# A change to a kernel

A Trainium2 kernel in Tile for eight cores. Each change is traced through the code before it is run; then its result is given, and at the end why.

## The inputs

From the reference program:

~~~python
kernel_name = 'mk_xattn_seq_d2_seqx_r4_41b850'
~~~

The reference program's inputs, by name, type and shape, before any split over the cores:

~~~text
x: bfloat16 [8, 512, 256]
ctx_1024: bfloat16 [8, 1024, 256]
L0_xattn_W_qkv: bfloat16 [768, 256]
L0_xattn_b_qkv: bfloat16 [768]
L0_xattn_W_o: bfloat16 [256, 256]
L0_xattn_b_o: bfloat16 [256]
L0_xattn_ln_gamma: bfloat16 [256]
L0_xattn_ln_beta: bfloat16 [256]
L1_xattn_Wq: bfloat16 [256, 256]
L1_xattn_bq: bfloat16 [256]
L1_xattn_Wk: bfloat16 [256, 256]
L1_xattn_bk: bfloat16 [256]
L1_xattn_Wv: bfloat16 [256, 256]
L1_xattn_bv: bfloat16 [256]
L1_xattn_Wo: bfloat16 [256, 256]
L1_xattn_bo: bfloat16 [256]
L1_xattn_ln_gamma: bfloat16 [256]
L1_xattn_ln_beta: bfloat16 [256]
~~~

## The kernel

This version passes the check below.

~~~python
import concourse.bass as bass
from concourse import mybir
BF = mybir.dt.bfloat16
F32 = mybir.dt.float32
I32 = mybir.dt.int32
ALU = mybir.AluOpType
ACTF = mybir.ActivationFunctionType
AX = mybir.AxisListType
ET = mybir.EngineType
ALL8 = ("core_a", "core_b", "hbm")
GROUPS = [list(range(8))]
def input_shard_spec():
    return {"x": (ALL8, None, None), "ctx_1024": (ALL8, None, None)}
def kernel(tc, ins, outs):
    from contextlib import ExitStack
    import struct
    nc = tc.nc
    P = 128
    NQT, NKT, QB = 4, 8, 256
    two_ones = struct.unpack("<f", struct.pack("<I", 0x3F803F80))[0]
    V, A, G, T, S = nc.vector, nc.scalar, nc.gpsimd, nc.tensor, nc.sync
    with ExitStack() as es:
        const = es.enter_context(tc.tile_pool(name="const", bufs=1))
        work = es.enter_context(tc.tile_pool(name="work", bufs=2))
        pp = es.enter_context(tc.tile_pool(name="pp", bufs=7))
        es.enter_context(tc.manual_schedule(engines={ET.PE, ET.Activation, ET.DVE, ET.SP}))
        ct = lambda shape, dt, name: const.tile(shape, dt, name=name)
        wt = lambda shape, dt, name: work.tile(shape, dt, name=name, tag=name)
        wqkv = [ct([P, 2, 256], BF, f"wqkv{i}") for i in range(3)]
        wsrc = ins["L0_xattn_W_qkv"][:, :].rearrange("(t p) c -> p t c", p=P)
        ctx = [ct([P, 4, 256], BF, f"ctx{i}") for i in range(2)]
        csrc = ins["ctx_1024"][0, :, :].rearrange("(p t) c -> p t c", p=P)
        xs = [ct([P, 2, 256], BF, f"xs{i}") for i in range(2)]
        xsrc = ins["x"][0, :, :].rearrange("(p t) c -> p t c", p=P)
        bqkv = ins["L0_xattn_b_qkv"]
        csplit = lambda ap: ap.rearrange("(c p) -> c p", p=P)
        brow0 = ct([6, P], BF, "brow0")
        S.dma_start(out=ctx[0][:], in_=csrc[:, 0:4, :])
        A.dma_start(out=wqkv[1][:], in_=wsrc[:, 2:4, :])
        S.dma_start(out=xs[0][:], in_=xsrc[:, 0:2, :])
        A.dma_start(out=wqkv[0][:], in_=wsrc[:, 0:2, :])
        S.dma_start(out=brow0[:], in_=csplit(bqkv[:]))
        A.dma_start(out=ctx[1][:], in_=csrc[:, 4:8, :])
        S.dma_start(out=wqkv[2][:], in_=wsrc[:, 4:6, :])
        A.preload_act_table_set("natural_log_exp_and_others")
        S.dma_start(out=xs[1][:], in_=xsrc[:, 2:4, :])
        u32 = lambda ap: ap.bitcast(F32)
        ident = ct([P, P], BF, "ident")
        G.memset(u32(ident[:]), two_ones)
        G.affine_select(out=ident[:], in_=ident[:], compare_op=ALU.is_equal, fill=0.0, base=0,
                        pattern=[[-1, P]], channel_multiplier=1)
        wqT = [ct([P, 2, 2, 2, 4, 2, 16], BF, f"wqT{l}") for l in range(2)]
        V.memset(u32(wqT[0][:].rearrange("p c a e j f d -> p (c a e j f d)")), 0.0)
        vaug = [[ct([P, 2, 16, 32], BF, f"vaug{l}_{k}") for k in range(NKT // 2)] for l in range(2)]
        for k in range(NKT // 2):
            G.memset(u32(vaug[0][k][:].rearrange("p k h e -> p (k h) e"))[:, :, 8:16], two_ones)
        brow1 = ct([10, P], BF, "brow1")
        for k, n in enumerate(("bq", "bk", "ln_gamma", "ln_beta", "bv")):
            G.dma_start(out=brow1[2 * k:2 * k + 2, :], in_=csplit(ins["L1_xattn_" + n][:]))
        wo = [ct([P, 2, 256], BF, f"wo{l}") for l in range(2)]
        S.dma_start(out=wo[0][:], in_=ins["L0_xattn_W_o"][:, :].rearrange("(t p) c -> p t c", p=P))
        w1 = {"Wo": wo[1]}
        for n in ("Wk", "Wv", "Wq"):
            w1[n] = ct([P, 2, 256], BF, "w1" + n)
        for n in ("Wk", "Wv", "Wq", "Wo"):
            S.dma_start(out=w1[n][:], in_=ins["L1_xattn_" + n][:, :].rearrange("(t p) c -> p t c", p=P))
        bc = {}
        for n, key in (("bo0", "L0_xattn_b_o"), ("g0", "L0_xattn_ln_gamma"), ("b0", "L0_xattn_ln_beta"), ("bo1", "L1_xattn_bo")):
            bc[n] = ct([P, 256], BF, "bc_" + n)
            S.dma_start(out=bc[n][:], in_=ins[key][:].partition_broadcast(P))
        ones = ct([P, P], F32, "ones")
        G.memset(ones[:], 1.0)
        G.memset(u32(wqT[1][:].rearrange("p c a e j f d -> p (c a e j f d)")), 0.0)
        wop = [ct([P, 2, 4, 4, 32], BF, f"wop{l}") for l in range(2)]
        for l in range(2):
            G.memset(u32(wop[l][:].rearrange("p o g j e -> p (o g j e)")), 0.0)
        for k in range(NKT // 2):
            G.memset(u32(vaug[1][k][:].rearrange("p k h e -> p (k h) e"))[:, :, 8:16], two_ones)
        bT0 = ct([P, 6], F32, "bT0")
        bT1 = ct([P, 10], F32, "bT1")
        qb = [ct([P, 2, 2], F32, f"qb{l}") for l in range(2)]
        emask = ct([P, 2], F32, "emask")
        def bias_cols(l, alloc=None):
            src, n, dst = ((brow0, 6, bT0), (brow1, 10, bT1))[l]
            ps = (alloc or mtile)(n, BF)
            T.transpose(ps[:], src[:], ident[0:n, 0:n])
            V.tensor_copy(dst[:], ps[:])
            V.tensor_tensor(qb[l][:], dst[:, 0:2].unsqueeze(2).to_broadcast([P, 2, 2]),
                            emask[:].unsqueeze(1).to_broadcast([P, 2, 2]), ALU.mult)
        def copy(out, in_, eng):
            A.copy(out, in_) if eng is A else eng.tensor_copy(out, in_)
        ctxT = [ct([P, 2, 512], BF, f"ctxT{i}") for i in range(2)]
        xT = [ct([P, 2, QB], BF, f"xT{i}") for i in range(2)]
        kT = [[ct([P, 1024], BF, f"kT{l}_{a}") for a in range(2)] for l in range(2)]
        qT = [[[ct([P, 2, QB], BF, f"qT{l}_{b}_{a}") for a in range(2)] for b in range(2)] for l in range(2)]
        turn, main = [0], {}
        def on(bank, n, dt):
            return (bank if dt == F32 else bank.bitcast(dt))[:, 0:n]
        def mtile(n, dt):
            turn[0] ^= 1
            return on(main["misc"][turn[0]][:], n, dt)
        def bank(ap):
            return lambda n, dt: on(ap, n, dt)
        def t_ctx(i, c, eng, alloc=mtile):
            ps = alloc(512, BF)
            for k in range(4):
                T.transpose(ps[:, k * P:(k + 1) * P], ctx[i][:, k, c * P:(c + 1) * P], ident[:])
            copy(ctxT[i][:, c, :], ps[:], eng)
        def t_x(i, eng, alloc=mtile):
            ps = alloc(512, BF)
            for c in range(2):
                for k in range(2):
                    T.transpose(ps[:, (2 * c + k) * P:(2 * c + k + 1) * P], xs[i][:, k, c * P:(c + 1) * P], ident[:])
            copy(xT[i][:].rearrange("p c q -> p (c q)"), ps[:], eng)
        def t_w(src, dst, eng, alloc=mtile):
            ps = alloc(512, BF)
            for c in range(2):
                for o in range(2):
                    T.transpose(ps[:, (2 * c + o) * P:(2 * c + o + 1) * P], src[:, o, c * P:(c + 1) * P], ident[:])
            copy(dst[:].rearrange("p c o -> p (c o)"), ps[:], eng)
        def t_wq(src, dst, engs, halves=(0, 1), alloc=mtile):
            n = len(halves)
            ps = alloc(256 * n, BF)
            for c in range(2):
                for k, o in enumerate(halves):
                    T.transpose(ps[:, (n * c + k) * P:(n * c + k + 1) * P], src[:, o, c * P:(c + 1) * P], ident[:])
            v = ps[:].rearrange("p (c n j e d) -> p c n j e d", c=2, n=n, j=4, e=2)
            for e in range(2):
                for k, o in enumerate(halves):
                    copy(dst[:, :, o, e, :, e, :], v[:, :, k, :, e, :], engs[e])
        def t_wh(src, dst, o, eng, alloc=mtile):
            ps = alloc(256, BF)
            for c in range(2):
                T.transpose(ps[:, c * P:(c + 1) * P], src[:, o, c * P:(c + 1) * P], ident[:])
            copy(dst[:, :, o * P:(o + 1) * P], ps[:].rearrange("p (c o) -> p c o", c=2), eng)
        def evac(out, ps, scale, b, eng):
            if eng is A:
                A.activation(out, ps, ACTF.Identity, bias=b, scale=(1.0 if scale is None else scale))
            elif scale is None:
                V.tensor_scalar(out, ps, b, None, ALU.add)
            else:
                V.tensor_scalar(out, ps, scale, b, ALU.mult, ALU.add)
        def proj_k(l, a, lo, n, w, scale, eng, alloc=mtile):
            ps = alloc(n, F32)
            h, r = lo // 512, lo % 512
            for c in range(2):
                T.matmul(ps[:], w[:, c, a * P:(a + 1) * P], ctxT[h][:, c, r:r + n], start=(c == 0), stop=(c == 1))
            evac(kT[l][a][:, lo:lo + n], ps[:], scale, (bT0, bT1)[l][:, 2 + a:3 + a], eng)
        def q_mm(l, a, e, srcT, ps):
            for c in range(2):
                T.matmul(ps, wqT[l][:, c, a, e].rearrange("p j f d -> p (j f d)"), srcT[:, c, :], start=(c == 0), stop=(c == 1))
        def proj_q1(l, b, a, e, srcT, scale, eng, alloc=mtile):
            ps = alloc(QB, F32)
            q_mm(l, a, e, srcT, ps[:])
            evac(qT[l][b][a][:, e, :], ps[:], scale, qb[l][:, a, e:e + 1], eng)
        def proj_q(l, b, a, srcT, scale, alloc=mtile):
            ps = alloc(2 * QB, F32)
            for e in range(2):
                q_mm(l, a, e, srcT, ps[:, e * QB:(e + 1) * QB])
            v = ps[:].rearrange("p (e q) -> p e q", e=2)
            bias = qb[l][:, a, :].unsqueeze(2).to_broadcast([P, 2, QB])
            if scale is None:
                V.tensor_tensor(qT[l][b][a][:], v, bias, ALU.add)
            else:
                V.scalar_tensor_tensor(qT[l][b][a][:], v, scale, bias, ALU.mult, ALU.add)
        def proj_v(l, kp, w, scale, eng, alloc=mtile):
            ps = alloc(512, F32)
            for kk in range(2):
                kt = 2 * kp + kk
                for c in range(2):
                    T.matmul(ps[:, kk * 256:(kk + 1) * 256], ctxT[kt // 4][:, c, (kt % 4) * P:(kt % 4 + 1) * P], w[:, c, :], start=(c == 0), stop=(c == 1))
            o = vaug[l][kp][:, :, :, 0:16]
            v = ps[:].rearrange("p (k h d) -> p k h d", k=2, d=16)
            if scale is None:
                copy(o, v, eng)
            else:
                V.tensor_scalar(o, v, scale, None, ALU.mult)
        plain = [(g, kp) for g in range(4) for kp in range(4)]
        first = [(g, kp) for h in range(2) for g in range(2) for kp in (2 * h, 2 * h + 1)] + plain[8:]
        units = [(l, b, g, kp, j) for l in range(2) for b in range(2) for g, kp in (plain if l or b else first) for j in range(4)]
        pvord = list(range(0, 8)) + list(range(16, 24)) + list(range(8, 16)) + list(range(24, len(units)))
        steps, p0 = [], 0
        while p0 < len(units):
            n = min(2 if len(steps) % 2 else 3, len(units) - p0)
            steps.append(list(range(p0, p0 + n)))
            p0 += n
        onT, where = {}, {}
        def scores(s):
            st = main["st2"] if s % 2 else main["st3"]
            for kk in range(2):
                for i, u in enumerate(steps[s]):
                    l, b, g, kp, j = units[u]
                    kt = kp * 2 + kk
                    T.matmul(st[:, i, kk * QB:(kk + 1) * QB], kT[l][g // 2][32 * j:32 * j + 32, kt * P:(kt + 1) * P],
                             qT[l][b][g // 2][32 * j:32 * j + 32, g % 2, :], start=True, stop=True)
        def expo(s):
            n = len(steps[s])
            st = main["st2"] if s % 2 else main["st3"]
            pt = pp.tile([P, n, 512], BF, name=f"pt{s % 2}", tag=f"pt{s % 2}")
            A.activation(pt[:], st[:, 0:n], ACTF.Exp, scale=0.25)
            for i, u in enumerate(steps[s]):
                where[u] = (pt, i)
        def norm(l, b, g):
            a = main["acc"][:, 0:QB]
            t1 = wt([P, QB // 32, 32], F32, "t1")
            V.transpose(t1[:].rearrange("p b e -> p (b e)"), a)
            rec = wt([P, QB // 32, 1], F32, "rec")
            V.reciprocal(rec[:], t1[:, :, 16:17])
            t2 = wt([P, QB // 32, 32], BF, "t2")
            V.tensor_tensor(t2[:], t1[:], rec[:].to_broadcast([P, QB // 32, 32]), ALU.mult)
            V.transpose(onT[(l, b)][:, g, :], t2[:].rearrange("p b e -> p (b e)"))
        def pv(us):
            l, b, g = units[us[0]][:3]
            if (l, b) not in onT:
                onT[(l, b)] = ct([P, 4, QB], BF, f"onT{l}_{b}")
            for kk in range(2):
                for u in us:
                    kp, j = units[u][3:]
                    pt, i = where[u]
                    h = (g // 2) * 8 + 2 * j + g % 2
                    T.matmul(main["acc"][32 * j:32 * j + 32, 0:QB], vaug[l][kp][:, kk, h, :], pt[:, i, kk * QB:(kk + 1) * QB],
                             start=(kp == 0 and kk == 0), stop=(kp == 3 and kk == 1))
            if units[us[-1]][3:] == (3, 3):
                norm(l, b, g)
        def out_proj(o, w, alloc=mtile):
            ps = alloc(512, F32)
            for t in range(2):
                for g in range(4):
                    T.matmul(ps[:, t * 256:(t + 1) * 256], o[:, g, t * P:(t + 1) * P], w[:, g, :], start=(g == 0), stop=(g == 3))
            return ps
        woT = [ct([P, 4, 256], BF, f"woT{l}") for l in range(2)]
        woTp = [ct([P, 2, 256], BF, f"woTp{l}") for l in range(2)]
        bof = [ct([P, 256], F32, f"bof{l}") for l in range(2)]
        def wo_pad(l, src):
            for o in range(2):
                for a in range(2):
                    G.tensor_copy(wop[l][:, o, 2 * a:2 * a + 2, :, 0:16].rearrange("p e j d -> p j e d"),
                                  src[:, o, a * P:(a + 1) * P].rearrange("p (j e d) -> p j e d", e=2, d=16))
        def t_wo(l, eng):
            ps = mtile(1024, BF)
            for g in range(4):
                for o in range(2):
                    T.transpose(ps[:, (2 * g + o) * P:(2 * g + o + 1) * P], wop[l][:, o, g].rearrange("p j e -> p (j e)"), ident[:])
            copy(woT[l][:].rearrange("p g o -> p (g o)"), ps[:], eng)
        bvl = [ct([P, 2, P], BF, f"bvl{l}") for l in range(2)]
        def bo_fold(l, scale, bcast):
            ps = mtile(256, F32)
            for c in range(2):
                V.tensor_copy(bvl[l][:, c, :], (bT0[:, 4 + c:5 + c], bT1[:, 8 + c:9 + c])[l].to_broadcast([P, P]))
            for c in range(2):
                T.matmul(ps[:], bvl[l][:, c, :], woTp[l][:, c, :], start=(c == 0), stop=(c == 1))
            if scale is None:
                V.tensor_tensor(bof[l][:], ps[:], bcast[:], ALU.add)
            else:
                V.scalar_tensor_tensor(bof[l][:], ps[:], scale, bcast[:], ALU.mult, ALU.add)
        xb0 = [ct([P, 2, 256], F32, f"xb0_{b}") for b in range(2)]
        xb1 = [ct([P, 2, 256], F32, f"xb1_{b}") for b in range(2)]
        gam, tern = {}, {}
        QN = ("Wk", "Wv", "Wq", "Wo")
        part, gm = ct([P, 4], F32, "part"), ct([P, 4], F32, "gm")
        thr = ct([P, 2, 4], F32, "thr")
        def quant_sum(i):
            V.tensor_reduce(part[:, i:i + 1], w1[QN[i]][:].rearrange("p t c -> p (t c)"), AX.X, ALU.add, apply_absolute_value=True)
        def quant_thr():
            ps = mtile(4, F32)
            T.matmul(ps[:], ones[:], part[:], start=True, stop=True)
            V.tensor_scalar(gm[:], ps[:], 1.0 / 65536, None, ALU.mult)
            V.tensor_scalar(thr[:, 0, :], gm[:], 1e-5, 0.5, ALU.add, ALU.mult)
            V.tensor_scalar(thr[:, 1, :], gm[:], 1e-5, -0.5, ALU.add, ALU.mult)
            for i, n in enumerate(QN):
                gam[n] = gm[:, i:i + 1]
        def quant(i):
            n = QN[i]
            lt = wt([P, 2, 256], BF, "lt")
            V.tensor_scalar(lt[:], w1[n][:], thr[:, 1, i:i + 1], None, ALU.is_lt)
            tr = ct([P, 2, 256], BF, "tern" + n)
            fl = lambda t: t[:].rearrange("p t c -> p (t c)")
            V.scalar_tensor_tensor(fl(tr), fl(w1[n]), thr[:, 0, i:i + 1], fl(lt), ALU.is_gt, ALU.subtract)
            tern[n] = tr
        def rstd(var, name):
            v = wt([P, 2, 1], F32, name + "v")
            V.tensor_scalar(v[:], var, 1e-5, None, ALU.add)
            y = wt([P, 2, 1], F32, name + "y")
            V.tensor_scalar(y[:].bitcast(I32), v[:].bitcast(I32), -0.5, float(0x5F3759DF), ALU.mult, ALU.add)
            for _ in range(3):
                a = wt([P, 2, 1], F32, name + "a")
                V.tensor_tensor(a[:], y[:], y[:], ALU.mult)
                V.tensor_tensor(a[:], a[:], v[:], ALU.mult)
                V.tensor_scalar(a[:], a[:], -0.5, 1.5, ALU.mult, ALU.add)
                y2 = wt([P, 2, 1], F32, name + "z")
                V.tensor_tensor(y2[:], y[:], a[:], ALU.mult)
                y = y2
            return y
        mid = {}
        def mid0(b):
            ps = out_proj(onT[(0, b)], woT[0])
            z = wt([P, 2, 256], F32, "z")
            mv = wt([P, 2, 2], F32, "mv")
            V.tensor_tensor(z[:].rearrange("p t c -> p (t c)"), ps[:], xb0[b][:].rearrange("p t c -> p (t c)"), ALU.add)
            for tt in range(2):
                st = wt([P, 6], F32, "st6")
                V.bn_stats(st[:], z[:, tt, :])
                V.bn_aggr(mv[:, tt, :], st[:])
            mid[b] = z, mv
        def mid1(b):
            z, mv = mid[b]
            r0 = rstd(mv[:, :, 1:2], "r0")
            mid[b] = z, mv, r0, wt([P, 2, 256], F32, "x1"), wt([P, 2, 2], F32, "mv1")
        def mid1x(b, tt):
            z, mv, r0, x1, mv1 = mid[b]
            V.tensor_scalar(x1[:, tt, :], z[:, tt, :], mv[:, tt, 0:1], r0[:, tt, :], ALU.subtract, ALU.mult)
            V.tensor_tensor(x1[:, tt, :], x1[:, tt, :], bc["g0"][:], ALU.mult)
            V.tensor_tensor(x1[:, tt, :], x1[:, tt, :], bc["b0"][:], ALU.add)
            st = wt([P, 6], F32, "st7")
            V.bn_stats(st[:], x1[:, tt, :])
            V.bn_aggr(mv1[:, tt, :], st[:])
            G.tensor_tensor(xb1[b][:, tt, :], x1[:, tt, :], bof[1][:], ALU.add)
        def mid1n(b):
            z, mv, r0, x1, mv1 = mid[b]
            r1 = rstd(mv1[:, :, 1:2], "r1")
            xn = wt([P, 2, 256], BF, "xn")
            for tt in range(2):
                V.tensor_scalar(xn[:, tt, :], x1[:, tt, :], mv1[:, tt, 0:1], r1[:, tt, :], ALU.subtract, ALU.mult)
            mid[b] = xn
        def mid2(b):
            xn = mid[b]
            xnT = wt([P, 2, QB], BF, "xnT")
            ps = mtile(2 * QB, BF)
            for c in range(2):
                for tt in range(2):
                    T.transpose(ps[:, (2 * c + tt) * P:(2 * c + tt + 1) * P], xn[:, tt, c * P:(c + 1) * P], ident[:])
            for c in range(2):
                V.tensor_scalar(xnT[:, c, :], ps[:, c * QB:(c + 1) * QB], bT1[:, 4 + c:5 + c], bT1[:, 6 + c:7 + c], ALU.mult, ALU.add)
            mid[b] = xnT
        outv = outs[0][:, :, :].rearrange("r (p t) c -> p r t c", p=P)
        def finish(b):
            y = ct([P, 512], BF, f"y{b}")
            ps = out_proj(onT[(1, b)], woT[1])
            V.scalar_tensor_tensor(y[:], ps[:], gam["Wo"], xb1[b][:].rearrange("p t c -> p (t c)"), ALU.mult, ALU.add)
            every = ct([P, 8, 512], BF, f"every{b}")
            with tc.collective(replica_groups=GROUPS, shared_outs=[every[:]], sems=1) as cc:
                (recv,) = cc.sems
                cc.remote_dma_broadcast_einops(every[:], y[:], remote_sem=recv, repeat="R p f -> S p R f")
                cc.wait_inc(recv, 16, acquire=[every[:]])
            for r0 in range(0, 8, 4):
                S.dma_start(out=outv[:, r0:r0 + 4, b * 2:b * 2 + 2, :],
                            in_=every[:, r0:r0 + 4, :].rearrange("p r (t c) -> p r t c", c=256))
        wkT = [ct([P, 2, 256], BF, f"wkT{l}") for l in range(2)]
        wvT = [ct([P, 2, 256], BF, f"wvT{l}") for l in range(2)]
        V.tensor_reduce(emask[:], ident[:].rearrange("p (j e d) -> p e j d", j=4, e=2), AX.XY, ALU.add)
        with tc.tile_pool(name="pro", bufs=1, space=bass.MemoryType.PSUM) as pro:
            pb = [pro.tile([P, 512], F32, name=f"pb{i}") for i in range(8)]
            on_ = lambda i: bank(pb[i][:])
            t_ctx(0, 0, V, on_(0))
            t_ctx(0, 1, A, on_(1))
            t_wh(wqkv[1], wkT[0], 0, V, on_(6))
            t_x(0, A, on_(2))
            t_wq(wqkv[0], wqT[0], [V, V], (0,), on_(7))
            bias_cols(0, on_(5))
            proj_k(0, 0, 0, 256, wkT[0], None, V, on_(3))
            proj_q1(0, 0, 0, 0, xT[0], None, A, on_(4))
            proj_k(0, 0, 256, 256, wkT[0], None, A, on_(6))
            proj_q1(0, 0, 0, 1, xT[0], None, V, on_(7))
            t_wh(wqkv[1], wkT[0], 1, V, on_(5))
        psum = es.enter_context(tc.tile_pool(name="psum", bufs=1, space=bass.MemoryType.PSUM, reuse_waits="tile"))
        main["st3"] = psum.tile([P, 3, 512], F32, name="st3")
        main["st2"] = psum.tile([P, 2, 512], F32, name="st2")
        main["acc"] = psum.tile([P, 512], F32, name="accb")
        main["misc"] = [psum.tile([P, 512], F32, name=f"misc{i}") for i in range(2)]
        scores(0)
        scores(1)
        t_wq(wqkv[0], wqT[0], [V, V], (1,))
        F = lambda f, *a: (lambda: f(*a))
        v0 = lambda kp: F(proj_v, 0, kp, wvT[0], None, V)
        k0 = lambda a, h: F(proj_k, 0, a, 512 * h, 512, wkT[0], None, V)
        q0 = lambda b, a: F(proj_q, 0, b, a, xT[b], None)
        k1 = lambda a, h: (lambda: proj_k(1, a, 512 * h, 512, wkT[1], gam["Wk"], V))
        v1 = lambda kp: (lambda: proj_v(1, kp, wvT[1], gam["Wv"], V))
        q1 = lambda b, a: (lambda: proj_q(1, b, a, mid[b], gam["Wq"]))
        pvq = []
        for i in range(0, len(pvord), 5):
            for u in pvord[i:i + 5]:
                if pvq and pvq[-1][0] == i and units[pvq[-1][1][0]][:3] == units[u][:3]:
                    pvq[-1][1].append(u)
                else:
                    pvq.append((i, [u]))
        behind = [False]
        def pv_next():
            i, us = pvq[0]
            if all(u in where for u in us):
                pvq.pop(0)
                pv(us)
                behind[0] = bool(pvq) and pvq[0][0] == i
        def xb():
            bo_fold(0, None, bc["bo0"])
            for t in range(NQT):
                G.tensor_tensor(xb0[t // 2][:, t % 2, :], xs[t // 2][:, t % 2, :], bof[0][:], ALU.add)
        wo_pad(0, wo[0])
        bg = {
            0: [F(t_ctx, 1, 0, V), F(t_ctx, 1, 1, V)],
            1: [k0(0, 1)],
            2: [F(t_w, wqkv[2], wvT[0], V)],
            3: [v0(0)],
            4: [v0(1)],
            5: [pv_next, v0(2)],
            6: [v0(3)],
            7: [pv_next, k0(1, 0)],
            8: [q0(0, 1)],
            9: [pv_next, k0(1, 1)],
            10: [pv_next],
            11: [pv_next, F(t_x, 1, V)],
            12: [pv_next, q0(1, 0)],
        }
        def at(m, *fs):
            bg.setdefault(m, []).extend(fs)
        def sums(*ks):
            for k in ks:
                quant_sum(k)
        for s in range(13, 110, 2):
            at(s, pv_next)
        def bo1():
            t_w(tern["Wo"], woTp[1], V)
            bo_fold(1, gam["Wo"][:], bc["bo1"])
        tw = lambda n, dst: (lambda: t_w(tern[n], dst, V))
        for k, fs in enumerate([
            [F(bias_cols, 1)], [q0(1, 1), F(sums, 0)], [F(t_w, wo[0], woTp[0], V), F(sums, 1)], [F(t_wo, 0, V)], [F(sums, 2, 3)], [xb],
            [quant_thr], [F(quant, 0)], [F(quant, 1)], [tw("Wk", wkT[1]), F(quant, 3), lambda: wo_pad(1, tern["Wo"])], [tw("Wv", wvT[1])], [F(quant, 2)], [k1(0, 0)],
            [lambda: t_w(tern["Wo"], woTp[1], V)], [F(mid0, 0)], [F(mid1, 0)], [lambda: t_wq(tern["Wq"], wqT[1], [V, V])],
            [lambda: bo_fold(1, gam["Wo"], bc["bo1"]), F(mid1x, 0, 0)], [k1(0, 1)], [F(mid1x, 0, 1)], [v1(0)], [F(mid1n, 0)], [v1(1)], [F(mid2, 0)], [F(t_wo, 1, V)],
            [q1(0, 0)], [v1(2)], [v1(3)], [k1(1, 0)], [k1(1, 1)], [q1(0, 1)]]):
            at(13 + k, *fs)
        at(54, F(mid0, 1))
        at(55, F(mid1, 1))
        at(57, F(mid1x, 1, 0))
        at(59, F(mid1x, 1, 1))
        at(61, F(mid1n, 1))
        at(63, F(mid2, 1))
        at(65, q1(1, 0))
        at(67, q1(1, 1))
        at(80, F(finish, 0))
        ns = len(steps)
        for s in range(ns):
            expo(s)
            if s + 2 < ns:
                scores(s + 2)
            if behind[0]:
                pv_next()
            for f in bg.get(s, []):
                f()
        while pvq:
            pv_next()
        finish(1)
~~~

## The check

Each version is built for the chip and then run in the instruction-level simulator with its race detector on. The run must end, and the outputs must be finite and agree with the reference within bounds. A version can fail by a data race, a semaphore race, a deadlock, NaN or inf, wrong values, a read of memory that it has not written, or a refusal by the build. The simulator fills memory that was never written with NaN and refuses most reads of bytes that still belong to an earlier tile. Tile gives a tile its slot at its first write; tiles of one tag take their slots in the order in which the code first writes them, while other ready work may be reordered; a deadlock over slots is found when the kernel is built. The race detector takes semaphore waits and drains, with what follows from them, as order. Queue order serves between TensorE's matmuls and transposes, except in the row-tile case below; on another engine it does not order a compute instruction's write after an earlier compute instruction's read, whatever the distance. It also counts as data races, when nothing orders them, two engines on one PSUM bank and 32-partition quadrant, reads included; two matmuls from different row tiles of one tiling mode into one bank and quadrant; and two Pool instructions in which different Q7 cores both read or both write the same 16 partitions, the cores being counted from each operand's start partition. A wait on an engine's compute instruction covers its earlier compute instructions. Most reads of SBUF or PSUM bytes last written under another tensor's name are refused, padding included.

## Change 1, to the kernel above

~~~diff
--- before.py
+++ after.py
@@ -243,10 +243,11 @@
                     T.transpose(ps[:, (2 * g + o) * P:(2 * g + o + 1) * P], wop[l][:, o, g].rearrange("p j e -> p (j e)"), ident[:])
             copy(woT[l][:].rearrange("p g o -> p (g o)"), ps[:], eng)
         bvl = [ct([P, 2, P], BF, f"bvl{l}") for l in range(2)]
+        def bv_lhs(l):
+            for c in range(2):
+                V.tensor_copy(bvl[l][:, c, :], (bT0[:, 4 + c:5 + c], bT1[:, 8 + c:9 + c])[l].to_broadcast([P, P]))
         def bo_fold(l, scale, bcast):
             ps = mtile(256, F32)
-            for c in range(2):
-                V.tensor_copy(bvl[l][:, c, :], (bT0[:, 4 + c:5 + c], bT1[:, 8 + c:9 + c])[l].to_broadcast([P, P]))
             for c in range(2):
                 T.matmul(ps[:], bvl[l][:, c, :], woTp[l][:, c, :], start=(c == 0), stop=(c == 1))
             if scale is None:
@@ -278,19 +279,9 @@
             V.scalar_tensor_tensor(fl(tr), fl(w1[n]), thr[:, 0, i:i + 1], fl(lt), ALU.is_gt, ALU.subtract)
             tern[n] = tr
         def rstd(var, name):
-            v = wt([P, 2, 1], F32, name + "v")
-            V.tensor_scalar(v[:], var, 1e-5, None, ALU.add)
-            y = wt([P, 2, 1], F32, name + "y")
-            V.tensor_scalar(y[:].bitcast(I32), v[:].bitcast(I32), -0.5, float(0x5F3759DF), ALU.mult, ALU.add)
-            for _ in range(3):
-                a = wt([P, 2, 1], F32, name + "a")
-                V.tensor_tensor(a[:], y[:], y[:], ALU.mult)
-                V.tensor_tensor(a[:], a[:], v[:], ALU.mult)
-                V.tensor_scalar(a[:], a[:], -0.5, 1.5, ALU.mult, ALU.add)
-                y2 = wt([P, 2, 1], F32, name + "z")
-                V.tensor_tensor(y2[:], y[:], a[:], ALU.mult)
-                y = y2
-            return y
+            r = wt([P, 2, 1], F32, name)
+            G.tensor_scalar(r[:], var, 1e-5, -0.5, ALU.add, ALU.pow)
+            return r
         mid = {}
         def mid0(b):
             ps = out_proj(onT[(0, b)], woT[0])
@@ -309,8 +300,10 @@
         def mid1x(b, tt):
             z, mv, r0, x1, mv1 = mid[b]
             V.tensor_scalar(x1[:, tt, :], z[:, tt, :], mv[:, tt, 0:1], r0[:, tt, :], ALU.subtract, ALU.mult)
-            V.tensor_tensor(x1[:, tt, :], x1[:, tt, :], bc["g0"][:], ALU.mult)
-            V.tensor_tensor(x1[:, tt, :], x1[:, tt, :], bc["b0"][:], ALU.add)
+            G.tensor_tensor(x1[:, tt, :], x1[:, tt, :], bc["g0"][:], ALU.mult)
+            G.tensor_tensor(x1[:, tt, :], x1[:, tt, :], bc["b0"][:], ALU.add)
+        def mid1s(b, tt):
+            z, mv, r0, x1, mv1 = mid[b]
             st = wt([P, 6], F32, "st7")
             V.bn_stats(st[:], x1[:, tt, :])
             V.bn_aggr(mv1[:, tt, :], st[:])
@@ -423,20 +416,19 @@
             bo_fold(1, gam["Wo"][:], bc["bo1"])
         tw = lambda n, dst: (lambda: t_w(tern[n], dst, V))
         for k, fs in enumerate([
-            [F(bias_cols, 1)], [q0(1, 1), F(sums, 0)], [F(t_w, wo[0], woTp[0], V), F(sums, 1)], [F(t_wo, 0, V)], [F(sums, 2, 3)], [xb],
+            [F(bias_cols, 1), F(bv_lhs, 0)], [q0(1, 1), F(sums, 0)], [F(t_w, wo[0], woTp[0], V), F(sums, 1)], [F(t_wo, 0, V)], [F(sums, 2, 3), F(bv_lhs, 1)], [xb],
             [quant_thr], [F(quant, 0)], [F(quant, 1)], [tw("Wk", wkT[1]), F(quant, 3), lambda: wo_pad(1, tern["Wo"])], [tw("Wv", wvT[1])], [F(quant, 2)], [k1(0, 0)],
-            [lambda: t_w(tern["Wo"], woTp[1], V)], [F(mid0, 0)], [F(mid1, 0)], [lambda: t_wq(tern["Wq"], wqT[1], [V, V])],
-            [lambda: bo_fold(1, gam["Wo"], bc["bo1"]), F(mid1x, 0, 0)], [k1(0, 1)], [F(mid1x, 0, 1)], [v1(0)], [F(mid1n, 0)], [v1(1)], [F(mid2, 0)], [F(t_wo, 1, V)],
-            [q1(0, 0)], [v1(2)], [v1(3)], [k1(1, 0)], [k1(1, 1)], [q1(0, 1)]]):
+            [lambda: t_w(tern["Wo"], woTp[1], V)], [F(mid0, 0), F(mid1, 0)], [lambda: t_wq(tern["Wq"], wqT[1], [V, V])],
+            [lambda: bo_fold(1, gam["Wo"], bc["bo1"]), F(mid1x, 0, 0)], [F(mid1x, 0, 1), k1(0, 1)], [v1(0)], [F(mid1s, 0, 0), F(mid1s, 0, 1)], [v1(1)], [F(mid1n, 0)], [v1(2)], [F(mid2, 0)], [F(t_wo, 1, V)],
+            [q1(0, 0)], [v1(3)], [k1(1, 0)], [k1(1, 1)], [q1(0, 1)]]):
             at(13 + k, *fs)
-        at(54, F(mid0, 1))
-        at(55, F(mid1, 1))
-        at(57, F(mid1x, 1, 0))
-        at(59, F(mid1x, 1, 1))
-        at(61, F(mid1n, 1))
-        at(63, F(mid2, 1))
-        at(65, q1(1, 0))
-        at(67, q1(1, 1))
+        at(54, F(mid0, 1), F(mid1, 1))
+        at(57, F(mid1x, 1, 0), F(mid1x, 1, 1))
+        at(60, F(mid1s, 1, 0), F(mid1s, 1, 1))
+        at(63, F(mid1n, 1))
+        at(66, F(mid2, 1))
+        at(68, q1(1, 0))
+        at(70, q1(1, 1))
         at(80, F(finish, 0))
         ns = len(steps)
         for s in range(ns):
~~~

### Trace

1. The diff, in order.
 - `bv_lhs(l)` takes the two broadcasts into `bvl[l]` ([P, 2, P] bf16, const pool) out of `bo_fold`.
 - `rstd` loses its Vector Newton chain and the tags ending in v, y, a and z. One `G.tensor_scalar(r[:], var, 1e-5, -0.5, ALU.add, ALU.pow)` into a work tile tagged `r0` or `r1` replaces them.
 - `mid1x` moves the gamma multiply and the beta add on `x1` to `G`. The new `mid1s` holds `bn_stats`, `bn_aggr` and the `xb1` add.
 - The background list becomes 30 entries in place of 31, and the later `at` calls move to 54, 57, 60, 63, 66, 68 and 70.

2. `bvl` and its sources. `bv_lhs(0)` runs at step 13 after `bias_cols(1)` and reads `bT0[:, 4:6]`, which `bias_cols(0, on_(5))` wrote whole in the prologue. `bv_lhs(1)` is in list entry 4, step 17, and reads `bT1[:, 8:10]`, written at step 13 by `V.tensor_copy(dst[:], ps[:])`. The readers are `bo_fold(0)` inside `xb`, entry 5 at step 18, and `bo_fold(1)` at step 29. Could a fold run with no `bv_lhs` before it? `bo1` also calls `bo_fold`, but nothing schedules `bo1`. Steps 13 < 18 and 17 < 29 close this. The V write to TensorE read edge is on a tile that Tile tracks.

3. The new list by number: 13 to 26 as before; 27 `mid0(0)` and `mid1(0)`; 28 `t_wq`; 29 `bo_fold(1)` and `mid1x(0,0)`; 30 `mid1x(0,1)` and `k1(0,1)`; 31 `v1(0)`; 32 both `mid1s`; 33 `v1(1)`; 34 `mid1n`; 35 `v1(2)`; 36 `mid2`; 37 `t_wo(1)`; 38 `q1(0,0)`; 39 `v1(3)`; 40 and 41 `k1(1,·)`; 42 `q1(0,1)`. No projection is lost: four `v1`, four `k1` (the first at 25) and two `q1` remain.

4. Is `onT[(0,0)]` complete at step 27? `mid0(0)` stays in entry 14, step 27, and the `pv_next` calls at odd steps are untouched and still precede the list at each step. The same program-order prefix of pv calls therefore comes before `mid0(0)`, and likewise for `mid0(1)` at 54. Moving `mid1` one step earlier only puts it straight after `mid0`, which sets the `z, mv` pair that it unpacks.

5. Tuple shapes in `mid[b]`. `mid0` stores two, `mid1` five, and `mid1x` and `mid1s` unpack five without storing. `mid1n` unpacks five and stores `xn`; `mid2` stores `xnT`. For b=0 the order is 27, 27, 29, 30, 32, 34, 36, then `q1` at 38. For b=1 it is 54, 54, 57, 60, 63, 66, then 68 and 70. The `q1` lambdas read `mid[b]` when called, so they get `xnT`.

6. Deadlines of the scores. Steps alternate three and two units, so unit 125 opens step 50 and unit 128, the first of layer 1, is first in step 51; `scores(51)` is issued at s=49. Layer-1 inputs end at 42. Unit 192, (l=1, b=1), lies in step 76, which holds 190 to 192, issued at s=74. `q1(1,0)` at 68 is earlier, and `q1(1,1)` at 70 is before the g=2 units, which start at 224. Layer-1 `vaug` is complete at 39, before any layer-1 pv can have its `where` entry. `finish(0)` at 80 keeps its position, with `woT[1]` written at 37.

7. The Pool `tensor_scalar`. `var` is `mv[:, :, 1:2]`, shape [P, 2, 1] with element step 2, and `r` is [P, 2, 1]. Both are fp32 in SBUF, so the rule that GpSimd cannot touch PSUM is kept. `bn_aggr(mv[:, tt, :], ...)` wrote both values for tt=0 and 1. Is `pow` refused on this engine? The Trainium skill does not say which ALU operations Pool takes; the operation is elementwise with two immediates. This remains the point without a closing rule. Numerically, variance plus 1e-5 is positive in ordinary rounding, so a power of -0.5 is finite and equals what three Newton steps approximated. The users `r0[:, tt, :]` and `r1[:, tt, :]` are [P, 1] fp32 as before.

8. Pool operands in `mid1x`. `x1[:, tt, :]` is [P, 256] fp32 in SBUF, and `bc["g0"]` and `bc["b0"]` are [P, 256] bf16 tiles filled by `S.dma_start`. The mix of fp32 and bf16 on Pool already occurs in `G.tensor_tensor(xb0..., xs..., bof[0]...)`, so its operands are of an accepted kind. The output covers the input exactly, so each element is read and replaced in place.

9. Order on `x1`. V writes slice tt, Pool multiplies, Pool adds, V reads it in `bn_stats`, Pool reads it for `xb1`, V reads it in `mid1n`. Can Pool, outside `manual_schedule`, take the add before the multiply? The add reads what the multiply wrote, a RAW edge that Tile records, and Tile makes every semaphore. As for Q7 cores, the skill page on GPSIMD warns that consecutive Pool instructions are no barrier between different cores. Here every operand starts at partition 0 and spans 128, so core k always handles partitions 16k to 16k+15. Neither cross-core reads nor cross-core writes arise.

10. Could two V instructions lose an edge because the Newton chain went? Its only outside edges were mv to v and y to the scaling. Both are now V to Pool and Pool to V edges on tiles `mv` or `mv1`, and `r`. `bn_aggr` on `mv1` for both tt at step 32 precedes `rstd` at 34.

11. Slots. `r0`, `r1`, `x1`, `mv1`, `z`, `mv`, `xn` and `xnT` are each allocated once per b, two times in two slots, so none waits for a release. `st7` is allocated four times in two slots, written and read only by V in program order; the third write follows reads whose instructions are earlier in that stream. No cycle over slots arises. SBUF use falls.

12. A wait cycle between V and Pool? V, PE and ACT follow program order, and Pool is ordered by dependency. At 27 Pool needs `mv`, already issued on V; at 29 V needs `r0`, whose producers all come earlier. At 32 Pool's `xb1` add needs `bof[1]`, written at 29. At 30 `k1(0,1)` needs nothing from Pool's new work. All edges point forward in program order, so this closes.

13. PSUM. `mtile` alternates two misc banks, and the dropped or moved calls change only which bank each caller gets. Each caller opens its matmul groups with `start=True` or writes transposes, and empties the bank through V. Tile tracks both misc tiles per bank. `bv_lhs` touches no PSUM. In `bo_fold` the matmul pair still runs c=0 with start and c=1 with stop.

14. Weighing. No write or read lost its producer, no slot is oversubscribed, and all new dependencies run forward. The riskiest new access is Pool's in-place `x1` chain between two V instructions; it closes on Tile's tracked RAW edges and on operands that all start at partition 0. The remaining doubt is whether `ALU.pow` is accepted on Pool, which would end in a refusal by the build. The forecast is a pass.

Verdict before the run: it passes the check (chance of passing: 88 in 100).

### Result

The version was refused by the build.

~~~text
AssertionError: tensor_scalar on nc.gpsimd: op0=add and op1=pow must each be one of bypass, add, subtract, mult, max, min, is_equal, is_gt, is_ge, is_le, is_lt, the Pool engine's TENSOR_SCALAR op set (neuron-cc: NCC_IXCG966 "Instruction engine check failed (Pool)"; a bit-vector op pair is a Vector-engine-only form there, NCC_IBIR766). not_equal and the bit-vector ops run on nc.vector.tensor_scalar; divide, pow, mod and abs_max on neither engine's tensor_scalar
~~~

## Trying a fix

Step 7 of the trace raised this point but left it open. The message refuses `tensor_scalar` on `nc.gpsimd` with op0=add and op1=pow, because Pool's set lacks `pow`. The change's line `G.tensor_scalar(r[:], var, 1e-5, -0.5, ALU.add, ALU.pow)` in `rstd` asks for it; `mid1` calls it first at step 27, and `mid1n` repeats it for `r1`. The message excludes `pow` on Vector's `tensor_scalar` too, so a change of engine alone is no cure. A repair has to form the inverse square root from accepted operations. The three Newton rounds need only `mult` and `add`, so they can run on Pool, where the change put `rstd`. The integer seed returns to Vector in its earlier accepted form. Both tags share this one helper.

~~~diff
--- before.py
+++ after.py
@@ -280,7 +280,17 @@
             tern[n] = tr
         def rstd(var, name):
-            r = wt([P, 2, 1], F32, name)
-            G.tensor_scalar(r[:], var, 1e-5, -0.5, ALU.add, ALU.pow)
-            return r
+            v = wt([P, 2, 1], F32, name + "v")
+            V.tensor_scalar(v[:], var, 1e-5, None, ALU.add)
+            y = wt([P, 2, 1], F32, name + "y")
+            V.tensor_scalar(y[:].bitcast(I32), v[:].bitcast(I32), -0.5, float(0x5F3759DF), ALU.mult, ALU.add)
+            for _ in range(3):
+                a = wt([P, 2, 1], F32, name + "a")
+                G.tensor_tensor(a[:], y[:], y[:], ALU.mult)
+                G.tensor_tensor(a[:], a[:], v[:], ALU.mult)
+                G.tensor_scalar(a[:], a[:], -0.5, 1.5, ALU.mult, ALU.add)
+                y2 = wt([P, 2, 1], F32, name + "z")
+                G.tensor_tensor(y2[:], y[:], a[:], ALU.mult)
+                y = y2
+            return y
         mid = {}
         def mid0(b):
~~~

No `pow` remains, and Pool's `tensor_scalar` now uses only `mult` and `add`. Each call writes three tiles under each of the tags ending in a and z, with two slots apiece; every reused slot waits only for earlier readers. All Pool operands start at partition 0, so each core keeps its own partitions. A second refusal could hide in the Pool multiplies of `mid1x`, but that is unlikely. A pass is expected. Chance of passing: 88 in 100.

The patched version passed the check.

The run confirms that the build accepts `rstd` without `pow`, and that the outputs hold; the patched version was not run on a chip. The patch cures the fault. It gives up part of the move to Pool: besides the integer seed, the `1e-5` add also went back to Vector, though Pool's `tensor_scalar` accepts `add`. The Newton rounds run on Pool, and no other line needs mending.

## Why change 1 failed

Each of the two operations of a Pool `tensor_scalar` has to belong to the set that Pool accepts for that instruction, and the build tests this when the instruction is made. The rule comes from the message. Before the change these lines were safe because the printed `rstd` never asked for a power: it used only `ALU.mult` and `ALU.add`, on Vector.

On a chip. The build refuses this version, so no program exists and nothing reaches a chip.

On a chip. The build refuses this version, so no program exists and nothing reaches a chip.

The trace in hindsight. Step 7 reached the right line and asked the right question, "Is `pow` refused on this engine?", but left it without a closing rule, and step 14 still forecast a pass. Step 3 calls entries 13 to 26 "as before", although the diff adds `bv_lhs` calls at 13 and 17, as step 2 had said; nothing turned on it. That the operation was elementwise with two immediates says nothing of which operations Pool's `tensor_scalar` accepts.

The printed code gave a warning. The removed `rstd` built the inverse root from a bit trick and three Newton rounds, and no `pow` stood anywhere in the passing kernel, so nothing printed vouched for the new operation. That is a hint and not the rule. The patched version's pass bears out the trace's deciding steps on order and slots, 9, 11 and 12, for the rest of the change; it says nothing of the single tiles tagged `r0` and `r1` in step 11, which the patched version does not have.

To carry over. When a change puts a new ALU op into a GpSimd `tensor_scalar`, check each of its two ops against the set that Pool's `tensor_scalar` accepts, and treat an op that the passing code never used there as open until a rule closes it.
